# A change to a kernel

A Trainium2 kernel in Tile for eight cores. Each change is traced through the code before it is run; then its result is given, and at the end why.

## The inputs

From the reference program:

~~~python
kernel_name = 'mk_macaron_d1_jaxref_r8_b5c540'
~~~

The reference program's inputs, by name, type and shape, before any split over the cores:

~~~text
L0_attn_hidden_states: bfloat16 [2, 1024, 128]
L0_attn_in_proj_w: bfloat16 [128, 512]
L0_attn_conv_w: bfloat16 [256, 4]
L0_attn_conv_b: bfloat16 [256]
L0_attn_x_proj_w: bfloat16 [256, 96]
L0_attn_dt_proj_w: bfloat16 [64, 256]
L0_attn_dt_bias: bfloat16 [256]
L0_attn_A_log: bfloat16 [256, 16]
L0_attn_D_param: bfloat16 [256]
L0_attn_out_proj_w: bfloat16 [256, 128]
L0_ffn_Wg: bfloat16 [128, 8]
L0_ffn_bg: bfloat16 [8]
L0_ffn_W1: bfloat16 [8, 128, 512]
L0_ffn_b1: bfloat16 [8, 512]
L0_ffn_W2: bfloat16 [8, 512, 128]
L0_ffn_b2: bfloat16 [8, 128]
L0_ffn_gamma: bfloat16 [128]
L0_ffn_beta: bfloat16 [128]
~~~

## The kernel

This version passes the check below. Lines that stand in the diff are not repeated here, as marked.

~~~python
import concourse.bass as bass
from concourse import mybir
AF = mybir.ActivationFunctionType
OP = mybir.AluOpType
AX = mybir.AxisListType
BF = mybir.dt.bfloat16
F32 = mybir.dt.float32
T = 256
E, C, DFF = 8, 4, 512
DI, DN, DTR = 256, 16, 64
GRP = [list(range(8))]
def input_shard_spec():
    return {}
def kernel(tc, ins, outs):
    nc = tc.nc
    out = outs[0]
    i = {k.replace("L0_attn_", "a_").replace("L0_ffn_", "f_"): v for k, v in ins.items()}
    pid = nc.partition_id()
    with (
        tc.sbuf_pool(name="sb", bufs=1) as sb,
        tc.sbuf_pool(name="wk", bufs=2) as wk,
        tc.sbuf_pool(name="hb", bufs=4) as hbp,
        tc.psum_pool(name="pa", bufs=2) as pa,
        tc.psum_pool(name="pb", bufs=3) as pb,
        tc.psum_pool(name="pc", bufs=1) as pc,
    ):
        V, S, G, P = nc.vector, nc.scalar, nc.gpsimd, nc.tensor
        def bc(ap, shape):
            return ap.to_broadcast(shape)
        alog = sb.tile([128, 2, DN], BF, name="alog")
        S.dma_start(out=alog[:], in_=i["a_A_log"][:, :].rearrange("(t p) n -> p t n", p=128))
        xs = sb.tile([128, 2, 128], BF, name="xs")
        xh = sb.tile([3, 128], BF, name="xh")
        xall = i["a_hidden_states"][:, :, :].flatten_outer_dims()
        nc.sync.dma_start(out=xs[:], in_=xall[bass.ds(pid * T, T), :].rearrange("(p b) d -> p b d", b=2))
        w1 = sb.tile([128, E, DFF], BF, name="w1")
        w1b = sb.tile([128, E, DFF], BF, name="w1b")
        w1p = sb.tile([128, E, DFF], BF, name="w1p")
        w2 = sb.tile([128, E, C, 128], BF, name="w2")
        wg_b = sb.tile([128, E], BF, name="wg_b")
        bg_b = sb.tile([128, E], BF, name="bg_b")
        def ld_w1(q, es):
            q.dma_start(out=w1[:, es, :], in_=i["f_W1"][es, :, :].rearrange("e d f -> d e f"))
        def ld_w1b(q, es):
            q.dma_start(out=w1b[:, es, :], in_=i["f_W1"][es, 127, :].partition_broadcast(128))
        def ld_w2(q, es):
# ... lines 47 to 65 stand in the diff
        eps = sb.tile([128, 1], F32, name="eps")
        V.memset(eps[:], 1e-5)
        ones = sb.tile([128, 512], BF, name="ones")
        V.memset(ones[:], 1.0)
        m8 = sb.tile([128, 8], F32, name="m8")
        V.memset(m8[:], 1.0)
        V.memset(m8[:, 0:1], 0.0)
        V.memset(m8[:, 4:5], 0.0)
        xt1 = sb.tile([128, 2, 128], BF, name="xt1")
        V.memset(xt1[96:128], 1.0)
        xth = sb.tile([128, 4], BF, name="xth")
        V.memset(xth[96:128], 1.0)
        xt2 = sb.tile([128, 2, 128], BF, name="xt2")
        V.memset(xt2[96:128], 1.0)
        own = sb.tile([128, 1], F32, name="own")
        V.tensor_copy(own[:], m8[:, bass.ds(pid, 1)])
        wrm = pb.tile([128, 512], F32, name="wrm", tag="b")
        for k in range(10):
            P.matmul(wrm[:], lhsT=ones[:, 0:128], rhs=ones[:], start=True, stop=True)
        vec_b = sb.tile([128, 3, 2], BF, name="vec_b")
        gb_b = sb.tile([128, 2, 128], BF, name="gb_b")
        b2_b = sb.tile([E, 128], BF, name="b2_b")
        G.dma_start(out=gb_b[:, 0, :], in_=i["f_gamma"][:].partition_broadcast(128))
        G.dma_start(out=gb_b[:, 1, :], in_=i["f_beta"][:].partition_broadcast(128))
        G.dma_start(out=b2_b[:], in_=i["f_b2"][:, :])
        for k, nm in enumerate(("a_conv_b", "a_dt_bias", "a_D_param")):
            G.dma_start(out=vec_b[:, k, :], in_=i[nm][:].rearrange("(t p) -> p t", p=128))
        xw = sb.tile([128, 2, DTR + 2 * DN], BF, name="xw")
        nc.sync.dma_start(out=xw[:], in_=i["a_x_proj_w"][:, :].rearrange("(t p) n -> p t n", p=128))
        dtw = sb.tile([DTR, DI], BF, name="dtw")
        nc.sync.dma_start(out=dtw[:], in_=i["a_dt_proj_w"][:, :])
        inw = sb.tile([128, 2 * DI], BF, name="inw")
        nc.sync.dma_start(out=inw[:], in_=i["a_in_proj_w"][:, :])
        cw_b = sb.tile([128, DI, 4], BF, name="cw_b")
        nc.sync.dma_start(out=cw_b[:], in_=i["a_conv_w"][:, :].partition_broadcast(128))
        ow = sb.tile([128, 2, 128], BF, name="ow")
        nc.sync.dma_start(out=ow[:], in_=i["a_out_proj_w"][:, :].rearrange("(t p) n -> p t n", p=128))
        aexp = sb.tile([128, 2, DN], F32, name="aexp")
        dum = sb.tile([128, 1], F32, name="dum")
        def preload(func, dep):
            S.activation(dum[0:dep.shape[0]], dep, func, scale=0.0)
        preload(AF.Exp, eps[:])
        S.activation(aexp[:], alog[:], AF.Exp)
        preload(AF.Sqrt, aexp[:, 0, 0:1])
        def stats(srcs, n, np_, tag, after=None, late=False):
            st = wk.tile([128, n, 6], F32, name="st" + tag, tag="st" + tag)
            mv = wk.tile([128, n, 2], F32, name="mv" + tag, tag="mv" + tag)
            for s in range(n):
                V.bn_stats(st[0:np_, s, :], srcs[s])
            for s in range(n):
                V.bn_aggr(mv[0:np_, s, :], st[0:np_, s, :])
            sd = wk.tile([128, n], F32, name="sd" + tag, tag="sd" + tag)
            rs = wk.tile([128, n], F32, name="rs" + tag, tag="rs" + tag)
            S.activation(sd[0:np_], mv[0:np_, :, 1], AF.Sqrt, bias=eps[0:np_, 0:1])
            def recip():
                V.reciprocal(rs[0:np_], sd[0:np_])
            if after:
                preload(after, sd[0:np_, 0:1])
            if late:
                return mv, rs, recip
            recip()
            return mv, rs
        def ln_res(dst, src, n, np_, tag, res, tmp):
            mv, rs, recip = stats([src[:, s, :] for s in range(n)], n, np_, tag, late=True)
            for s in range(n):
                V.scalar_tensor_tensor(tmp[:, s, :], src[:, s, :], mv[0:np_, s, 0:1], gam[0:np_, 0, :], op0=OP.subtract, op1=OP.mult)
            recip()
            for s in range(n):
                V.scalar_tensor_tensor(dst[:, s, :], tmp[:, s, :], rs[0:np_, s:s + 1], res[:, s, :], op0=OP.mult, op1=OP.add)
        def norm(dst, src, mv, rs, s, np_=128):
            return V.tensor_scalar(dst, src, mv[0:np_, s, 0:1], rs[0:np_, s:s + 1], op0=OP.subtract, op1=OP.mult)
        def gate(l, n):
            t = lambda nm, w: wk.tile([128, n, w], F32, name=nm, tag=nm)
            mx = t("mx", 8)
            for s in range(n):
                V.max(mx[:, s, :], l[:, s, :])
            lm = t("lm", E)
            V.tensor_tensor(lm[:], l[:], bc(mx[:, :, 0:1], [128, n, E]), op=OP.subtract)
            th = t("th", E)
            S.activation(th[:], lm[:], AF.Tanh, scale=0.5)
            mk = t("mk", E)
            V.tensor_tensor(mk[:], l[:], bc(mx[:, :, 1:2], [128, n, E]), op=OP.is_ge)
            den = t("den", E)
            V.tensor_scalar(den[:], th[:], -1.0, 1.0, op0=OP.mult, op1=OP.add)
            V.reciprocal(den[:], den[:])
            ex = t("ex", E)
            V.scalar_tensor_tensor(ex[:], th[:], 1.0, den[:], op0=OP.add, op1=OP.mult)
            em = t("em", E)
            V.tensor_tensor(em[:], mk[:], ex[:], op=OP.mult)
            s1, s2 = t("s1", 1), t("s2", 1)
            V.tensor_reduce(s1[:, :, 0], ex[:], axis=AX.X, op=OP.add)
            V.tensor_reduce(s2[:, :, 0], em[:], axis=AX.X, op=OP.add)
            V.scalar_tensor_tensor(s2[:], s1[:], 1e-8, s2[:], op0=OP.mult, op1=OP.add)
            V.reciprocal(s2[:], s2[:])
            cw = t("cw", E)
            V.tensor_tensor(cw[:], em[:], bc(s2[:], [128, n, E]), op=OP.mult)
            return cw
        def w1_expert(dst, e, rhs):
            for c in range(C):
# ... lines 165 to 264 stand in the diff
                P.transpose(ohp[:], ohs[:], idf[:])
                self.o = wk.tile([3, 128], F32, name="oho", tag="oho")
                V.tensor_copy(self.o[:], ohp[:])
        wgf = sb.tile([128, E], F32, name="wgf")
        bgf = sb.tile([128, E], F32, name="bgf")
# ... lines 270 to 293 stand in the diff
        xhres = sb.tile([3, 128], F32, name="xhres")
# ... lines 295 to 309 stand in the diff
            V.tensor_tensor(dst.rearrange("p n (a b) -> p n a b", b=2), bc(idb[:].rearrange("p (a b) -> p a b", b=2).unsqueeze(1), [128, n, 64, 2]),
# ... lines 311 to 350 stand in the diff
        xmp = pb.tile([128, 3, 128], BF, name="xmp", tag="b")
        xT = sb.tile([128, 4 + T], BF, name="xT")
        n1 = wk.tile([128, 2, 128], F32, name="n1", tag="n1")
        nh = wk.tile([3, 2, 128], F32, name="nh", tag="nh")
        xmh = sb.tile([3, 128], BF, name="xmh")
        ln_res(nh[:, 1:2, :], halo.o[:].unsqueeze(1), 1, 3, "h", xhres[:].unsqueeze(1), nh[:, 0:1, :])
        ln_res(x1, acc1, 2, 128, "a", xres, n1)
        mvh, rsh = stats([nh[:, 1, :]], 1, 3, "h")
        norm(xmh[:], nh[:, 1, :], mvh, rsh, 0, 3)
        mv, rs = stats([x1[:, s, :] for s in range(2)], 2, 128, "a", after=AF.Silu)
        for s in range(2):
            norm(xm[:, s, :], x1[:, s, :], mv, rs, s)
            P.transpose(xmp[:, s, :], xm[:, s, :], idb[:])
        P.transpose(xmp[:, 2, 0:3], xmh[:], idb[0:3, 0:3])
        xTs = xT[:, 4:4 + T].rearrange("p (t s) -> p s t", s=2)
        V.tensor_scalar(xT[:, 1:4], xmp[:, 2, 0:3], own[:, 0:1], None, op0=OP.mult)
        xc = V.tensor_copy(xTs, xmp[:, 0:2, :])
        with tc.issue_after(xc.ins):
            diag(diagA[:, 1], DN, aneg2[:, 1])
        zp = pb.tile([128, 2, T], F32, name="zp", tag="b")
        for t in range(2):
            P.matmul(zp[:, t, :], lhsT=inw[:, DI + t * 128:DI + (t + 1) * 128], rhs=xT[:, 4:4 + T], start=True, stop=True)
        sz = sb.tile([128, 2, T], BF, name="sz")
        S.activation(sz[:], zp[:], AF.Silu)
        up = [pb.tile([128, T], F32, name=f"up{t}", tag="b") for t in range(2)]
        u = sb.tile([128, 2, T], BF, name="u")
        for t in range(2):
            for k in (3, 2, 1, 0):
                P.matmul(up[t][:], lhsT=wk4[:, k, t * 128:(t + 1) * 128], rhs=xT[:, 1 + k:1 + k + T], start=(k == 3), stop=(k == 0))
            S.activation(u[:, t, :], up[t][:], AF.Silu, bias=vec[:, 0, t:t + 1])
        preload(AF.Softplus, u[:, 1, T - 1:T])
        dt = sb.tile([128, 2, T], BF, name="dt")
        for t in range(2):
            dtp = pb.tile([128, T], F32, name="dtp", tag="b")
            for k in range(2):
                P.matmul(dtp[:], lhsT=wdt[:, k, t * 128:(t + 1) * 128], rhs=u[:, k, :], start=(k == 0), stop=(k == 1))
            S.activation(dt[:, t, :], dtp[:], AF.Softplus, bias=vec[:, 1, t:t + 1])
        preload(AF.Exp, dt[:, 1, T - 1:T])
        dtu = sb.tile([128, 2, T], BF, name="dtu")
        dtuT = sb.tile([128, 2, 2, 128], BF, name="dtuT")
        cum = sb.tile([128, 2, T], BF, name="cum")
        hs = sb.tile([128, 2, DN, T], BF, name="hs")
        hc = sb.tile([128, 2, DN, T], BF, name="hc")
        ec = sb.tile([128, 2, 4, 4, T], BF, name="ec")
        crep = sb.tile([128, T], BF, name="crep")
# ... lines 396 to 402 stand in the diff
            for t in range(2):
                P.matmul(btp[:, b, :], lhsT=u[:, t, b * 128:(b + 1) * 128], rhs=xw[:, t, DTR:DTR + DN], start=(t == 0), stop=(t == 1))
        V.tensor_copy(bT[:], bc(btp[:].unsqueeze(3), [128, 2, DN, 2]))
        for b in range(2):
            diag(dB[:, b, 0:8], 8, bT[:, b, 0:8])
            G.tensor_tensor(dB[:, b, 8:16], bc(idb[:].unsqueeze(1), [128, 8, 128]), bc(bT[:, b, 8:16, 0:1], [128, 8, 128]), op=OP.mult)
        bcp = pb.tile([128, T], F32, name="bcp", tag="b")
# ... lines 410 to 416 stand in the diff
        def exp_dA(t, g):
            for h in range(2):
                n0 = 4 * g + 2 * h
                ap = pb.tile([128, 2, T], F32, name="ap", tag="b")
                for k in range(2):
                    P.matmul(ap[:, k, :], lhsT=diagA[:, t, n0 + k, :], rhs=dt[:, t, :], start=True, stop=True)
                S.activation(dA[:, t, n0:n0 + 2, 1:T], ap[:, :, 1:T], AF.Exp)
        db = {}
        ns = lambda g: slice(4 * g, 4 * g + 4)
        def mm_db(t, g):
            db[t, g] = pa.tile([128, 4, T], F32, name="db", tag="a")
            for h in range(2):
                for b in range(2):
                    P.matmul(db[t, g][:, 2 * h:2 * h + 2, b * 128:(b + 1) * 128], lhsT=dtuT[:, t, b, :],
                             rhs=dB[:, b, 4 * g + 2 * h:4 * g + 2 * h + 2, :], start=True, stop=True)
        def scan(t, g):
            fl = lambda a: a.rearrange("p n t -> p (n t)")
            V.tensor_tensor_scan(fl(hs[:, t, ns(g), :]), fl(dA[:, t, ns(g), :]), fl(db[t, g][:]), 0.0, op0=OP.mult, op1=OP.add)
        def ec_(eng, t, c):
            eng.tensor_tensor(ec[:, t, c], ec[:, t, c], bc(crep[:].unsqueeze(1), [128, 4, T]), op=OP.mult)
        def hc_(eng, t, g):
            eng.tensor_tensor(hc[:, t, ns(g), :], hs[:, t, ns(g), :], bcast[:, ns(g), :], op=OP.mult)
        def cum_(t):
            V.tensor_tensor_scan(cum[:, t, :], ones[:, 0:T], dt[:, t, :], 0.0, op0=OP.mult, op1=OP.add)
# ... lines 441 to 450 stand in the diff
                ep = pb.tile([128, 2, T], F32, name="ep", tag="b")
                q = 2 * (c // 2) + b
# ... lines 453 to 464 stand in the diff
                dup = pc.tile([128, 2, 128], BF, name="dup", tag="c")
                for b in range(2):
                    P.transpose(dup[:, b, :], dtu[:, t, b * 128:(b + 1) * 128], idb[:])
# ... lines 468 to 479 stand in the diff
                if j == 3:
                    V.tensor_copy(snd[:, 0, 0], hs[:, 0, :, T - 1])
                    S.activation(pz[:], pz[:], AF.Exp)
                    V.tensor_scalar(snd[:, 1], pz[:], own[:, 0:1], None, op0=OP.mult)
                if j == 6:
                    V.tensor_copy(snd[:, 0, 1, 0:12], hs[:, 1, 0:12, T - 1])
                if j + 2 < 8:
                    exp_dA(*seq[j + 2])
                exp_E(*seq[j])
                if j < 6:
                    ec_(G, *seq[j])
                if j in (1, 3, 5):
                    c_copy(j // 2)
                if j == 6:
                    c_copy(3)
                if j == 2:
                    hc_(G, 0, 0)
                if j + 2 < 8:
                    mm_db(*seq[j + 2])
            V.tensor_copy(snd[:, 0, 1, 12:16], hs[:, 1, 12:16, T - 1])
        preload(AF.Sqrt, ec[:, 1, 3, 3, T - 1:T])
        with tc.collective(replica_groups=GRP, shared_outs=[gat[:, 3:11, :]], sems=1) as cc:
# ... lines 502 to 509 stand in the diff
        for t, g in seq:
            if (t, g) != (0, 0):
                hc_(V, t, g)
            y_sum(t, g)
        ec_(V, 1, 2)
        ec_(V, 1, 3)
        rec = sb.tile([128, 3, 64], F32, name="rec")
        hin = sb.tile([128, 32], F32, name="hin")
        with tc.high_priority():
            V.tensor_copy(rec[:], gat[:, bass.ds(pid, 3), :])
            V.tensor_tensor(hin[:], rec[:, 0, 0:32], rec[:, 1, 32:64], op=OP.mult)
            V.tensor_tensor(hin[:], hin[:], rec[:, 1, 0:32], op=OP.add)
            V.tensor_tensor(hin[:], hin[:], rec[:, 2, 32:64], op=OP.mult)
            hib = sb.tile([128, 2, 8, DN], BF, name="hib")
            wide = lambda a: bc(a.rearrange("p (t n) -> p t n", t=2).unsqueeze(2), [128, 2, 8, DN])
            V.tensor_tensor(hib[:], wide(hin[:]), wide(rec[:, 2, 0:32]), op=OP.add)
            wp = pc.tile([128, 8, 4, 8], F32, name="wp", tag="c")
            for t in range(2):
                P.matmul(wp[:, 4 * t:4 * t + 4].rearrange("p q r k -> p (q r k)"), lhsT=hib[:, t].rearrange("p k n -> p (k n)"), rhs=idb[:], start=True, stop=True)
            V.tensor_tensor(w32[:].rearrange("p q (r x) -> p q r x", x=40)[:, :, :, 0:8], wp[:],
                            bc(m16o[:].unsqueeze(1).unsqueeze(1), [128, 8, 4, 8]), op=OP.mult)
        yg = sb.tile([128, 2, T], BF, name="yg")
        for t in range(2):
            for r in range(4):
                for q in range(4):
                    c, k = jmap[t, q, r]
                    P.matmul(yp[t][32 * q:32 * q + 32, :], lhsT=w32[:, 4 * t + q, 32 * r:32 * r + 32], rhs=ec[:, t, c, k, :],
                             start=False, stop=False, skip_group_check=True, tile_position=(0, 32 * q))
            P.matmul(yp[t], lhsT=idb[:], rhs=du[:, t, :], start=False, stop=True, skip_group_check=True)
            V.tensor_tensor(yg[:, t, :], yp[t], sz[:, t, :], op=OP.mult)
        op = pc.tile([128, 2, 128], F32, name="op", tag="c")
        for s in range(2):
            for t in range(2):
                P.matmul(op[:, s, :], lhsT=yg[:, t, s::2], rhs=ow[:, t, :], start=(t == 0), stop=(t == 1))
        x2 = sb.tile([128, 2, 128], F32, name="x2")
# ... lines 545 to 552 stand in the diff
        for s in range(2):
            norm(xn[:, s, :], x2[:, s, :], mv, rs, s)
            P.transpose(xtp[:, s, :], xn[:, s, :], idf[:])
        xr2 = sb.tile([128, 2, 128], F32, name="xr2")
        G.tensor_tensor(xr2[:], x2[:], bc(gam[:, 1, :].unsqueeze(1), [128, 2, 128]), op=OP.add)
        acc2 = sb.tile([128, 2, 128], F32, name="acc2")
        moe(xn, xtp, xt2, 2, acc2, 0)
        yo = sb.tile([128, 2, 128], BF, name="yo")
        n2 = wk.tile([128, 2, 128], F32, name="n2", tag="n1")
        ln_res(yo, acc2, 2, 128, "a", xr2, n2)
        fin = sb.tile([128, 8, 256], BF, name="fin")
        with tc.collective(replica_groups=GRP, shared_outs=[fin[:]], sems=1) as cc:
            (recv,) = cc.sems
            inc = cc.remote_dma_broadcast_einops(fin[:], yo[:].rearrange("p s d -> p (s d)"), remote_sem=recv, repeat="R p f -> S p R f")
            cc.wait_inc(recv, inc, acquire=[fin[:]])
        nc.sync.dma_start(out=out[:, :, :].rearrange("b (r p s) d -> p (b r) (s d)", r=4, s=2), in_=fin[:])
~~~

## The check

Each version is built for the chip and then run in the instruction-level simulator with its race detector on. The run must end, and the outputs must be finite and agree with the reference within bounds. A version can fail by a data race, a semaphore race, a deadlock, NaN or inf, wrong values, a read of memory that it has not written, or a refusal by the build. The simulator fills memory that was never written with NaN and refuses most reads of bytes that still belong to an earlier tile. Tile gives a tile its slot at its first write; tiles of one tag take their slots in the order in which the code first writes them, while other ready work may be reordered; a deadlock over slots is found when the kernel is built.

## Change 1, to the kernel above

~~~diff
--- before.py
+++ after.py
@@ -47,19 +47,18 @@
             q.dma_start(out=w2[:, es, :, :], in_=i["f_W2"][es, :, :].rearrange("e (p c) d -> p e c d", c=C))
         e0, e1 = slice(0, 1), slice(1, 2)
         ld_w1(S, e0)
+        nc.sync.dma_start(out=xh[:], in_=xall[bass.ds(((pid + 7) % 8) * T + (T - 3), 3), :])
         ld_w1b(nc.sync, e0)
+        nc.sync.dma_start(out=w1p[127:128, :, :], in_=i["f_b1"][:, :].unsqueeze(0))
         ld_w1(nc.sync, e1)
-        nc.sync.dma_start(out=w1p[127:128, :, :], in_=i["f_b1"][:, :].unsqueeze(0))
         ld_w1b(nc.sync, e1)
         G.dma_start(out=wg_b[:], in_=i["f_Wg"][:, :])
         G.dma_start(out=bg_b[:], in_=i["f_bg"][:].partition_broadcast(128))
-        nc.sync.dma_start(out=xh[:], in_=xall[bass.ds(((pid + 7) % 8) * T + (T - 3), 3), :])
-        ld_w2(nc.sync, slice(0, 2))
-        for g in range(1, 4):
-            es = slice(2 * g, 2 * g + 2)
-            ld_w1(nc.sync, es)
-            ld_w1b(nc.sync, es)
-            ld_w2(nc.sync, es)
+        for g in range(4):
+            if g < 3:
+                ld_w1(nc.sync, slice(2 * g + 2, 2 * g + 4))
+                ld_w1b(nc.sync, slice(2 * g + 2, 2 * g + 4))
+            ld_w2(nc.sync, slice(2 * g, 2 * g + 2))
         idf = sb.tile([128, 128], F32, name="idf")
         G.memset(idf[:], 0.0)
         G.affine_select(out=idf[:], in_=idf[:], compare_op=OP.not_equal, fill=1.0, base=0, pattern=[[-1, 128]], channel_multiplier=1)
@@ -165,100 +164,110 @@
                 P.matmul(dst(c), lhsT=w1p[:, e, c::C], rhs=rhs, start=True, stop=True)
         hps = {}
         def moe(xn, xtp, xt, n, acc, warm, prep=None, halo=None):
-            xc = V.tensor_copy(xt[0:127], xtp[0:127, 0:2, :])
+            V.tensor_copy(xt[0:127], xtp[0:127, 0:2, :])
             xtf = wk.tile([128, n, 128], F32, name="xtf", tag="xtf")
             S.activation(xtf[:, 0:2, :], xtp[:, 0:2, :], AF.Copy)
             if halo:
-                with tc.issue_after(xc.ins):
-                    xhp = halo.norm()
-                    V.tensor_copy(xth[0:127, 0:3], xhp[0:127, 0:3])
-                    V.tensor_copy(xtf[:, 2, :], xhp[:])
+                V.tensor_copy(xth[0:127, 0:3], halo.xt[0:127, 0:3])
+                V.tensor_copy(xtf[:, 2, :], halo.xt[:])
             rhs = xt[:].rearrange("p s t -> p (s t)")
             hp = {}
             def w1m(e):
-                hp[e] = pa.tile([128, C, T], F32, name="hp", tag="a")
-                w1_expert(lambda c: hp[e][:, c, :], e, rhs)
-            w1m(0)
-            lg = pc.tile([128, n, E], F32, name="lg", tag="c")
-            for s in range(n):
-                P.matmul(lg[:, s, :], lhsT=xtf[:, s, :], rhs=wgf[:], start=True, stop=True)
-            l = wk.tile([128, n, E], F32, name="l", tag="l")
-            V.tensor_tensor(l[:], lg[:], bc(bgf[:].unsqueeze(1), [128, n, E]), op=OP.add)
-            cw = gate(l, n)
-            ct = last = None
-            hs = {}
-            for e in range(E):
-                if e > 0:
-                    w1m(e)
+                if e < E:
+                    hp[e] = pa.tile([128, C, T], F32, name="hp", tag="a")
+                    w1_expert(lambda c: hp[e][:, c, :], e, rhs)
+            with tc.manual_schedule(engines={mybir.EngineType.PE}):
+                w1m(0)
+                lg = pc.tile([128, n, E], F32, name="lg", tag="c")
+                for s in range(n):
+                    P.matmul(lg[:, s, :], lhsT=xtf[:, s, :], rhs=wgf[:], start=True, stop=True)
+                w1m(1)
+                l = wk.tile([128, n, E], F32, name="l", tag="l")
+                V.tensor_tensor(l[:], lg[:], bc(bgf[:].unsqueeze(1), [128, n, E]), op=OP.add)
+                cw = gate(l, n)
+                ct = last = None
+                hs = {}
+                for e in range(E):
+                    hs[e] = hbp.tile([128, C, T], BF, name="h", tag="h")
+                    S.activation(hs[e][:], hp[e][:], AF.Gelu)
+                    w1m(e + 2)
+                    if halo and e == 6:
+                        halo.w1(1)
+                    yp = pb.tile([128, 2, 128], F32, name="yp", tag="b")
+                    for s in range(2):
+                        for c in range(C):
+                            P.matmul(yp[:, s, :], lhsT=hs[e][:, c, s * 128:(s + 1) * 128], rhs=w2[:, e, c, :], start=(c == 0), stop=(c == C - 1))
+                    for s in range(2):
+                        if e == 0:
+                            V.tensor_scalar(acc[:, s, :], yp[:, s, :], cw[:, s, e:e + 1], None, op0=OP.mult)
+                        else:
+                            last = V.scalar_tensor_tensor(acc[:, s, :], yp[:, s, :], cw[:, s, e:e + 1], acc[:, s, :], op0=OP.mult, op1=OP.add)
+                    if prep:
+                        if last is None:
+                            prep(e)
+                        else:
+                            with tc.issue_after(last.ins):
+                                prep(e)
+                    if e == 3:
+                        ctp = pc.tile([E, n, 128], F32, name="ctp", tag="c")
+                        for s in range(n):
+                            P.transpose(ctp[:, s, :], cw[:, s, :], idf[:])
+                        ct = wk.tile([E, n, 128], BF, name="ct", tag="ct")
+                        V.tensor_copy(ct[:], ctp[:])
+                    if e == 4:
+                        b2t = pc.tile([128, 2, 128], F32, name="b2t", tag="c")
+                        for s in range(2):
+                            P.matmul(b2t[:, s, :], lhsT=ct[:, s, :], rhs=b2_b[:], start=True, stop=True)
+                        V.tensor_tensor(acc[:], acc[:], b2t[:], op=OP.add)
+                        if halo:
+                            halo.cw(cw)
+                    if halo and e == 5:
+                        halo.w1(0)
+                    if halo and e == 6:
+                        halo.w2(0, ct)
+                fin = hs[E - 1]
                 if halo:
-                    halo.w1(e)
-                hs[e] = hbp.tile([128, C, T], BF, name="h", tag="h")
-                S.activation(hs[e][:], hp[e][:], AF.Gelu)
-                if halo and e % 4 == 3:
-                    halo.gelu(e // 4, cw)
-                yp = pb.tile([128, 2, 128], F32, name="yp", tag="b")
-                for s in range(2):
+                    halo.w2(1, ct)
+                    with tc.issue_after(halo.last.ins):
+                        preload(AF.Sqrt, fin[:, C - 1, T - 1:T])
+                    halo.out()
+                else:
+                    preload(AF.Sqrt, fin[:, C - 1, T - 1:T])
+                if warm:
+                    wrm = pc.tile([128, 512], F32, name="wrm", tag="c")
+                    for k in range(warm):
+                        P.matmul(wrm[:], lhsT=fin[:, 0, 0:128], rhs=ones[:], start=True, stop=True)
+        class Halo:
+            parts = (range(0, 6), range(6, 8))
+            def __init__(self, mv, rs):
+                norm(xnh[0:3], xh[:], mv, rs, 0, 3)
+                self.xt = pc.tile([128, 128], F32, name="xhp", tag="c")
+                P.transpose(self.xt[:], xnh[:], idf[:])
+                self.hw = {}
+            def cw(self, cw):
+                cd = wk.tile([3, E, 3], F32, name="cd", tag="cd")
+                V.tensor_tensor(cd[:], bc(cw[0:3, 2, :].unsqueeze(2), [3, E, 3]), bc(idf[0:3, 0:3].unsqueeze(1), [3, E, 3]), op=OP.mult)
+                cbp = pc.tile([128, E, 3], F32, name="cbp", tag="c")
+                P.matmul(cbp[:].rearrange("p e t -> p (e t)"), lhsT=onef[:], rhs=cd[:].rearrange("p e t -> p (e t)"), start=True, stop=True)
+                self.cb = wk.tile([128, E, 3], F32, name="cb", tag="cb")
+                V.tensor_copy(self.cb[:], cbp[:])
+            def w1(self, k):
+                es = self.parts[k]
+                hh = pc.tile([128, len(es), C, 3], F32, name="hh", tag="c")
+                for j, e in enumerate(es):
+                    w1_expert(lambda c: hh[:, j, c, :], e, xth[:, 0:3])
+                hg = wk.tile([128, len(es), C, 3], BF, name="hg", tag=f"hg{k}")
+                self.last = S.activation(hg[:], hh[:], AF.Gelu)
+                self.hw[k] = wk.tile([128, len(es), C, 3], BF, name="hw", tag=f"hw{k}")
+                V.tensor_tensor(self.hw[k][:], hg[:], bc(self.cb[:, es[0]:es[-1] + 1, :].unsqueeze(2), [128, len(es), C, 3]), op=OP.mult)
+            def w2(self, k, ct):
+                if k == 0:
+                    self.oh = pb.tile([128, 3], F32, name="oh", tag="b")
+                    P.matmul(self.oh[:], lhsT=b2_b[:], rhs=ct[:, 2, 0:3], start=True, stop=False)
+                for j, e in enumerate(self.parts[k]):
                     for c in range(C):
-                        P.matmul(yp[:, s, :], lhsT=hs[e][:, c, s * 128:(s + 1) * 128], rhs=w2[:, e, c, :], start=(c == 0), stop=(c == C - 1))
-                for s in range(2):
-                    if e == 0:
-                        V.tensor_scalar(acc[:, s, :], yp[:, s, :], cw[:, s, e:e + 1], None, op0=OP.mult)
-                    else:
-                        last = V.scalar_tensor_tensor(acc[:, s, :], yp[:, s, :], cw[:, s, e:e + 1], acc[:, s, :], op0=OP.mult, op1=OP.add)
-                if prep:
-                    if last is None:
-                        prep(e)
-                    else:
-                        with tc.issue_after(last.ins):
-                            prep(e)
-                if e == 2:
-                    ctp = pc.tile([E, n, 128], F32, name="ctp", tag="c")
-                    for s in range(n):
-                        P.transpose(ctp[:, s, :], cw[:, s, :], idf[:])
-                    ct = wk.tile([E, n, 128], BF, name="ct", tag="ct")
-                    V.tensor_copy(ct[:], ctp[:])
-                    b2t = pc.tile([128, 2, 128], F32, name="b2t", tag="c")
-                    for s in range(2):
-                        P.matmul(b2t[:, s, :], lhsT=ct[:, s, :], rhs=b2_b[:], start=True, stop=True)
-                    V.tensor_tensor(acc[:], acc[:], b2t[:], op=OP.add)
-            if halo:
-                halo.w2(ct)
-            preload(AF.Sqrt, hs[E - 1][:, C - 1, T - 1:T])
-            wrm = pc.tile([128, 512], F32, name="wrm", tag="c")
-            for k in range(warm):
-                P.matmul(wrm[:], lhsT=hs[E - 1][:, 0, 0:128], rhs=ones[:], start=True, stop=True)
-        class Halo:
-            def __init__(self):
-                self.hh = {}
-                self.hw = {}
-            def norm(self):
-                mvh, rsh = stats([xh[:]], 1, 3, "h", after=AF.Gelu)
-                norm(xnh[0:3], xh[:], mvh, rsh, 0, 3)
-                xhp = pc.tile([128, 128], F32, name="xhp", tag="c")
-                P.transpose(xhp[:], xnh[:], idf[:])
-                return xhp
-            def w1(self, e):
-                if e % 4 == 0:
-                    self.hh[e // 4] = pc.tile([128, 4, C, 3], F32, name="hh", tag="c")
-                w1_expert(lambda c: self.hh[e // 4][:, e % 4, c, :], e, xth[:, 0:3])
-            def gelu(self, k, cw):
-                hg = wk.tile([128, 4, C, 3], BF, name="hg", tag="hg")
-                S.activation(hg[:], self.hh[k][:], AF.Gelu)
-                if k == 0:
-                    cd = wk.tile([3, E, 3], F32, name="cd", tag="cd")
-                    V.tensor_tensor(cd[:], bc(cw[0:3, 2, :].unsqueeze(2), [3, E, 3]), bc(idf[0:3, 0:3].unsqueeze(1), [3, E, 3]), op=OP.mult)
-                    cbp = pc.tile([128, E, 3], F32, name="cbp", tag="c")
-                    P.matmul(cbp[:].rearrange("p e t -> p (e t)"), lhsT=onef[:], rhs=cd[:].rearrange("p e t -> p (e t)"), start=True, stop=True)
-                    self.cb = wk.tile([128, E, 3], F32, name="cb", tag="cb")
-                    V.tensor_copy(self.cb[:], cbp[:])
-                self.hw[k] = wk.tile([128, 4, C, 3], BF, name="hw", tag="hw")
-                V.tensor_tensor(self.hw[k][:], hg[:], bc(self.cb[:, 4 * k:4 * k + 4, :].unsqueeze(2), [128, 4, C, 3]), op=OP.mult)
-            def w2(self, ct):
-                self.oh = pc.tile([128, 3], F32, name="oh", tag="c")
-                P.matmul(self.oh[:], lhsT=b2_b[:], rhs=ct[:, 2, 0:3], start=True, stop=False)
-                for e in range(E):
-                    for c in range(C):
-                        P.matmul(self.oh[:], lhsT=w2[:, e, c, :], rhs=self.hw[e // 4][:, e % 4, c, :], start=False, stop=(e == E - 1 and c == C - 1))
+                        P.matmul(self.oh[:], lhsT=w2[:, e, c, :], rhs=self.hw[k][:, j, c, :], start=False, stop=(e == E - 1 and c == C - 1))
+            def out(self):
                 ohs = wk.tile([128, 3], F32, name="ohs", tag="ohs")
                 V.tensor_copy(ohs[:], self.oh[:])
                 ohp = pc.tile([3, 128], F32, name="ohp", tag="c")
@@ -270,24 +279,30 @@
         onef = sb.tile([3, 128], F32, name="onef")
         xnh = sb.tile([128, 128], F32, name="xnh")
         def w1_sub(eng, es):
-            eng.tensor_tensor(w1p[0:127, es], w1[0:127, es], w1b[0:127, es], op=OP.subtract)
+            return eng.tensor_tensor(w1p[0:127, es], w1[0:127, es], w1b[0:127, es], op=OP.subtract)
+        G.memset(xnh[:], 0.0)
+        gat = sb.tile([128, 11, 64], F32, name="gat")
+        G.memset(gat[:, 0:3, :], 0.0)
+        w32 = sb.tile([128, 8, 160], BF, name="w32")
+        G.memset(w32[:], 0.0)
+        dA = sb.tile([128, 2, DN, T], F32, name="dA")
+        G.memset(dA[:, :, :, 0:1], 0.0)
         mv, rs = stats([xs[:, 0, :], xs[:, 1, :]], 2, 128, "a")
+        mvh, rsh = stats([xh[:]], 1, 3, "h", after=AF.Gelu)
         xn = wk.tile([128, 2, 128], F32, name="xn", tag="xn")
         xtp = pb.tile([128, 2, 128], F32, name="xtp", tag="b")
         for s in range(2):
             nrm = norm(xn[:, s, :], xs[:, s, :], mv, rs, s)
             P.transpose(xtp[:, s, :], xn[:, s, :], idf[:])
         with tc.issue_after(nrm.ins):
+            halo = Halo(mvh, rsh)
             w1_sub(V, e0)
             V.tensor_copy(wgf[:], wg_b[:])
             V.tensor_copy(bgf[:], bg_b[:])
         V.memset(onef[:], 1.0)
-        G.memset(xnh[:], 0.0)
-        w1_sub(G, e1)
-        for e in range(2, E):
-            w1_sub(G, slice(e, e + 1))
+        for e in (2, 3, 4, 6):
+            wsub = w1_sub(G, slice(e, e + 1))
         idb = sb.tile([128, 128], BF, name="idb")
-        id32 = sb.tile([128, 32], BF, name="id32")
         m16 = sb.tile([128, 8], F32, name="m16")
         gam = sb.tile([128, 2, 128], F32, name="gam")
         xres = sb.tile([128, 2, 128], F32, name="xres")
@@ -295,15 +310,13 @@
         vec = sb.tile([128, 3, 2], F32, name="vec")
         aneg = sb.tile([128, 2, DN], F32, name="aneg")
         diagA = sb.tile([128, 2, DN, 128], BF, name="diagA")
-        selA = sb.tile([128, 2, 4, 8, DN], BF, name="selA")
+        selA = w1[:].rearrange("p e f -> p (e f)").rearrange("p (t j n) -> p t j n", t=2, n=DN)
+        dB = w1b[:].rearrange("p e f -> p (e f)").rearrange("p (b n j) -> p b n j", b=2, n=DN)
         xb4 = sb.tile([128, 2, 4, 32], BF, name="xb4")
         xc8 = sb.tile([128, 2, 8, DN], BF, name="xc8")
         wk4 = sb.tile([128, 4, DI], BF, name="wk4")
         xwT = sb.tile([DTR, 2, 128], BF, name="xwT")
         wdt = sb.tile([128, 2, DI], BF, name="wdt")
-        dA = sb.tile([128, 2, DN, T], F32, name="dA")
-        gat = sb.tile([128, 11, 64], F32, name="gat")
-        w32 = sb.tile([128, 8, 160], BF, name="w32")
         m16o = sb.tile([128, 8], F32, name="m16o")
         aneg2 = sb.tile([128, 2, DN, 2], BF, name="aneg2")
         def diag(dst, n, src2):
@@ -311,40 +324,39 @@
                             bc(src2.unsqueeze(2), [128, n, 64, 2]), op=OP.mult)
         def prep(e):
             if e == 0:
+                w1_sub(V, e1)
                 V.tensor_copy(idb[:], idf[:])
                 V.tensor_scalar(gam[:], gb_b[:], 0.5, None, op0=OP.mult)
                 V.tensor_scalar(aneg[:], aexp[:], -1.0, None, op0=OP.mult)
                 V.tensor_copy(aneg2[:], bc(aneg[:].unsqueeze(3), [128, 2, DN, 2]))
-                G.tensor_tensor(wk4[:], bc(inw[:, 0:DI].unsqueeze(1), [128, 4, DI]), cw_b[:].rearrange("p c k -> p k c"), op=OP.mult)
-                G.tensor_tensor(xhres[:], xh[:], gam[0:3, 1, :], op=OP.add)
-                G.tensor_tensor(xres[:], xs[:], bc(gam[:, 1, :].unsqueeze(1), [128, 2, 128]), op=OP.add)
+                with tc.issue_after(wsub.ins):
+                    G.tensor_tensor(xhres[:], xh[:], gam[0:3, 1, :], op=OP.add)
+                    G.tensor_tensor(xres[:], xs[:], bc(gam[:, 1, :].unsqueeze(1), [128, 2, 128]), op=OP.add)
+                    G.tensor_tensor(wk4[:], bc(inw[:, 0:DI].unsqueeze(1), [128, 4, DI]), cw_b[:].rearrange("p c k -> p k c"), op=OP.mult)
+                    G.tensor_copy(xb4[:], bc(xw[:, :, DTR:].unsqueeze(2), [128, 2, 4, 32]))
+                    G.tensor_copy(xc8[:], bc(xw[:, :, DTR + DN:].unsqueeze(2), [128, 2, 8, DN]))
+                    for t in range(2):
+                        G.tensor_tensor(selA[:, t], bc(idb[:].unsqueeze(2), [128, 128, DN]), bc(aneg2[:, t, :, 0].unsqueeze(1), [128, 128, DN]), op=OP.mult)
             if e == 1:
-                V.tensor_reduce(id32[:], idf[:].rearrange("p (q c) -> p c q", q=4), axis=AX.X, op=OP.max)
+                w1_sub(V, slice(5, 6))
                 V.tensor_copy(vec[:], vec_b[:])
             if e == 2:
-                diag(diagA[:, 0], DN, aneg2[:, 0])
                 xwp = pc.tile([DTR, 2, 128], BF, name="xwp", tag="c")
                 for t in range(2):
                     P.transpose(xwp[:, t, :], xw[:, t, 0:DTR], idb[:])
                 S.activation(xwT[:], xwp[:], AF.Copy)
+                w1_sub(V, slice(7, 8))
             if e == 3:
                 V.tensor_reduce(m16[:], idf[:].rearrange("p (k n) -> p k n", n=16), axis=AX.X, op=OP.max)
                 V.tensor_scalar(m16o[:], m16[:], own[:, 0:1], None, op0=OP.mult)
-                G.memset(dA[:, :, :, 0:1], 0.0)
-                G.memset(gat[:, 0:3, :], 0.0)
-                G.memset(w32[:], 0.0)
-                G.tensor_copy(xb4[:], bc(xw[:, :, DTR:].unsqueeze(2), [128, 2, 4, 32]))
-                G.tensor_copy(xc8[:], bc(xw[:, :, DTR + DN:].unsqueeze(2), [128, 2, 8, DN]))
-                for t in range(2):
-                    G.tensor_tensor(selA[:, t].rearrange("p r k n -> p (r k) n"), bc(id32[:].unsqueeze(2), [128, 32, DN]),
-                                    bc(aneg[:, t, :].unsqueeze(1), [128, 32, DN]), op=OP.mult)
+            if e == 4:
+                diag(diagA[:, 0], DN, aneg2[:, 0])
             if e == 5:
                 wdp = pc.tile([128, 2, DI], F32, name="wdp", tag="c")
                 for t in range(2):
                     P.matmul(wdp[:, t, :], lhsT=xwT[:, t, :], rhs=dtw[:], start=True, stop=True)
                 S.activation(wdt[:], wdp[:], AF.Copy)
         acc1 = sb.tile([128, 2, 128], F32, name="acc1")
-        halo = Halo()
         moe(xn, xtp, xt1, 3, acc1, 14, prep, halo)
         x1 = sb.tile([128, 2, 128], F32, name="x1")
         xm = sb.tile([128, 2, 128], BF, name="xm")
@@ -396,7 +408,6 @@
         du = sb.tile([128, 2, T], BF, name="du")
         bcast = sb.tile([128, DN, T], BF, name="bcast")
         bT = sb.tile([128, 2, DN, 2], BF, name="bT")
-        dB = sb.tile([128, 2, DN, 128], BF, name="dB")
         jmap = {}
         btp = pc.tile([128, 2, DN], F32, name="btp", tag="c")
         for b in range(2):
@@ -410,7 +421,6 @@
         for t in range(2):
             P.matmul(bcp[:], lhsT=xb4[:, t].rearrange("p a b -> p (a b)"), rhs=u[:, t, :], start=(t == 0), stop=(t == 1))
         bcr = sb.tile([128, T], BF, name="bcr")
-        V.tensor_copy(bcr[:], bcp[:])
         crp = pb.tile([128, T], F32, name="crp", tag="b")
         for t in range(2):
             P.matmul(crp[:], lhsT=xc8[:, t].rearrange("p a b -> p (a b)"), rhs=u[:, t, :], start=(t == 0), stop=(t == 1))
@@ -441,10 +451,9 @@
         def c_copy(g):
             for h in range(2):
                 bp = pb.tile([128, 2, T], F32, name="bp", tag="b")
-                row = 32 * ((2 * g + h) % 4)
                 for k in range(2):
                     n = DN + 4 * g + 2 * h + k
-                    P.matmul(bp[:, k, :], lhsT=bc(id32[row:row + 32, n:n + 1], [32, 128]), rhs=bcr[row:row + 32, :], start=True, stop=True)
+                    P.matmul(bp[:, k, :], lhsT=bc(idb[:, n:n + 1], [128, 128]), rhs=bcr[:], start=True, stop=True)
                 S.activation(bcast[:, 4 * g + 2 * h:4 * g + 2 * h + 2, :], bp[:], AF.Copy)
         def exp_E(t, c):
             for b in range(2):
@@ -453,12 +462,15 @@
                 for k in range(2):
                     r = 2 * (c % 2) + k
                     jmap[t, q, r] = (c, 2 * b + k)
-                    P.matmul(ep[:, k, :], lhsT=selA[32 * q:32 * q + 32, t, r].rearrange("p k n -> p (k n)"), rhs=cum[32 * q:32 * q + 32, t, :], start=True, stop=True)
+                    P.matmul(ep[:, k, :], lhsT=selA[:, t, 32 * q + 8 * r:32 * q + 8 * r + 8].rearrange("p k n -> p (k n)"), rhs=cum[:, t, :], start=True, stop=True)
                 S.activation(ec[:, t, c, 2 * b:2 * b + 2], ep[:], AF.Exp)
         seq = [(t, g) for t in range(2) for g in range(4)]
         snd = sb.tile([128, 2, 2, DN], F32, name="snd")
         pz = sb.tile([128, 2, DN], F32, name="pz")
         with tc.manual_schedule(engines={mybir.EngineType.PE, mybir.EngineType.Activation, mybir.EngineType.DVE, mybir.EngineType.Pool}):
+            wrm = pc.tile([128, 512], F32, name="wrm", tag="c")
+            for k in range(6):
+                P.matmul(wrm[:], lhsT=u[:, 1, 0:128], rhs=ones[:], start=True, stop=True)
             exp_dA(0, 0)
             for t in range(2):
                 V.tensor_tensor(dtu[:, t, :], dt[:, t, :], u[:, t, :], op=OP.mult)
@@ -468,12 +480,13 @@
                 V.tensor_copy(dtuT[:, t], dup[:])
             mm_db(0, 0)
             exp_dA(0, 1)
-            V.tensor_copy(crep[:], crp[:])
-            cum_(0)
             mm_db(0, 1)
             for j in range(8):
                 scan(*seq[j])
                 if j == 0:
+                    cum_(0)
+                    V.tensor_copy(crep[:], crp[:])
+                    V.tensor_copy(bcr[:], bcp[:])
                     cum_(1)
                     G.tensor_tensor(du[:], u[:], bc(vec[:, 2, :].unsqueeze(2), [128, 2, T]), op=OP.mult)
                     G.tensor_tensor(pz[:], aneg[:], bc(cum[:, :, T - 1:T], [128, 2, DN]), op=OP.mult)
@@ -502,8 +515,7 @@
             (recv,) = cc.sems
             inc = cc.remote_dma_broadcast_einops(gat[:, 3:11, :], snd[:].rearrange("p a t n -> p (a t n)"), remote_sem=recv, repeat="R p f -> S p R f")
             cc.wait_inc(recv, inc, acquire=[gat[:, 3:11, :]])
-        yps = pa.tile([128, 2, 512], F32, name="yps", tag="a")
-        yp = [yps[:, t, 0:T] for t in range(2)]
+        yp = [pa.tile([128, T], F32, name=f"yps{t}", tag="a")[:] for t in range(2)]
         def y_sum(t, g):
             for k in range(4):
                 P.matmul(yp[t], lhsT=idb[:], rhs=hc[:, t, 4 * g + k, :], start=(4 * g + k == 0), stop=False, skip_group_check=True)
@@ -545,8 +557,7 @@
         wrm = pb.tile([128, 512], F32, name="wrm", tag="b")
         for k in range(7):
             P.matmul(wrm[:], lhsT=yg[:, 1, 0:128], rhs=ones[:], start=True, stop=True)
-        for s in range(2):
-            V.tensor_tensor(x2[:, s, :], x1[:, s, :], op[:, s, :], op=OP.add)
+        V.tensor_tensor(x2[:], x1[:], op[:], op=OP.add)
         mv, rs = stats([x2[:, s, :] for s in range(2)], 2, 128, "a", after=AF.Gelu)
         xn = wk.tile([128, 2, 128], F32, name="xn", tag="xn")
         xtp = pb.tile([128, 2, 128], F32, name="xtp2", tag="b")
~~~

### Trace

1. Hunks in order.
   - DMA order on the sync queue: `xh`, `w1p[127:128]`, `w1`, `w1b` and `w2` loads are moved.
   - `moe`: PE under `tc.manual_schedule`, `w1m(e)` issued two experts ahead (tag "a", 2 slots), and `ctp`, `b2t` and the halo pieces placed at e = 3 to 6 (tag "c", 1 slot).
   - `Halo`: split into parts of 6 and 2 experts. `xhp` is made in `__init__`, and `oh` moves to tag "b".
   - Setup: the memsets of `gat`, `w32` and `dA` move up; `w1_sub` on Pool covers only experts 2, 3, 4 and 6.
   - `selA` becomes a view of `w1`, `dB` a view of `w1b`; `id32` goes.
   - `prep`: gains `w1_sub(V, ...)` for experts 1, 5 and 7, and writes `selA` at e = 0.
   - Later: `c_copy` and `exp_E` contract over 128 rows, there is a `wrm` warm-up in tag "c", `bcr` and `crep` copies move to j = 0, and `yps` becomes two tiles in tag "a". The `x2` add is merged into one instruction.

2. Sync loads. The new loop gives g = 0: `w1`/`w1b` for 2:4 and `w2` for 0:2; g = 1: 4:6 and 2:4; g = 2: 6:8 and 4:6; g = 3: only `w2` 6:8. With the e0 and e1 loads above it, all eight experts of `w1`, `w1b` and `w2` are loaded. Each load comes before its uses in the code, so Tile's read-after-write tracking covers them.

3. PSUM total. Tag "a": 2 slots of `[128, C, T]` F32 = 4 KiB = 2 banks each, 4 banks. Tag "b": 3 banks. Tag "c": 1 bank. That is 8 of 8, unchanged. The new `hh` for part 0 is 6·4·3·4 = 288 bytes and fits one bank. SBUF shrinks: `dB` (8192 bytes) and `selA` (2048 bytes) no longer have their own tiles.

4. Tag "c" order within the first `moe`: `xhp`, `lg`, `xwp` (e = 2), `ctp` (3), `b2t`, `cbp` (4), `wdp`, `hh` (5), `hh` (6), `ohp`, `wrm`. Could the single slot lock up under the fixed PE order? `lg` needs `xhp` released, which happens at `V.tensor_copy(xtf[:, 2, :], halo.xt[:])`, and `lg` needs that copy anyway. Each later tile's reader on V or S depends only on PE work issued earlier. `hh` part 0 is read by a Gelu, then `hh` part 1 follows. No cycle appears here.

5. Tag "b" around `oh`: at e = 6 `yp` takes a slot, `oh` takes another and is held through `halo.w2(1, ct)`, and `yp` for e = 7 takes the third. Three slots suffice. Tag "a": `w1m(e + 2)` needs `hp[e]` released by `S.activation(hs[e][:], hp[e][:], AF.Gelu)`, issued just before it. `w1m(8)` and `w1m(9)` are stopped by `if e < E`.

6. Who writes `w1p` before each `w1m` reads it? `w1_expert` reads `lhsT=w1p[:, e, c::C]`, all 128 partitions. The writers are the DMA of row 127 (`out=w1p[127:128, :, :]`) and `w1_sub`, which writes `w1p[0:127, es]`. By trace order:
   - before `moe`: `w1_sub(V, e0)`, then `for e in (2, 3, 4, 6): wsub = w1_sub(G, ...)`; the old `w1_sub(G, e1)` is removed.
   - in `moe`: `w1m(0)`, the `lg` matmuls, `w1m(1)`, then the loop.
   - in the loop at e = 0: Gelu, `w1m(2)`, the `yp` matmuls, and then `prep(0)`, whose first line is `w1_sub(V, e1)`.

7. Is expert 1 really unwritten at `w1m(1)`? `e1` is `slice(1, 2)`. The printed setup block holds no other subtraction for it, and `prep(0)` is called only after the e = 0 accumulations. So `w1m(1)` is traced ahead of the only writer of `w1p[0:127, 1]`. Tile derives its dependencies from access history as traced: the matmul has no writer to wait for on those 127 rows, and the later subtraction gets a write-after-read wait on the matmul.

   The fixed PE order confirms it. `w1m(1)` precedes the `yp` matmuls of e = 0, and `prep(0)`'s V write must wait for `w1m(1)` to finish reading. No schedule can place the write first. For c = 0 to 3 the stationary operand `w1p[:, 1, c::4]` holds 127 rows of never-written SBUF, which the simulator fills with NaN. The result would go to `hp[1]`, through Gelu, into `hs[1]` and then `acc1`.

8. The same question for the others. `w1m(5)` is issued at e = 3 and its writer at `prep(1)`; `w1m(7)` is issued at e = 5 and its writer at `prep(2)`. Experts 2, 3, 4 and 6 are written before `moe`. Expert 1 is the only one read ahead of its writer. The second `moe` call would find all rows written.

9. Aliasing of `selA` on `w1`. The view has 2·128·16 = 4096 elements per partition, as has `w1` (8·512). `selA[:, 0]` covers experts 0 to 3 and `selA[:, 1]` covers 4 to 7. `prep(0)` writes both halves by `G.tensor_tensor(selA[:, t], ...)`. After that, `prep(1)` traces `w1_sub(V, slice(5, 6))` and `prep(2)` traces `w1_sub(V, slice(7, 8))`, which read `w1[0:127, 5]` and `w1[0:127, 7]`.

   Expert 5 is flat 2560 to 3071, that is `selA[:, 1, 32:64]`. Tile orders these as reads after the Pool write, so no race arises. But the values are the identity times `aneg2` in place of weights, mostly zeros, so experts 5 and 7 would be finite and wrong in both `moe` calls. This is a second, independent fault, met later than step 7.

10. `dB` on `w1b`: the writes to `dB` come after the first `moe`, and the last `w1b` read is `prep(2)`. This closes by trace order.

11. `xnh`: `G.memset(xnh[:], 0.0)` now precedes `Halo(mvh, rsh)`, whose `norm` writes rows 0:3 before the transpose. `mvh, rsh` come from `stats` called above it. The class body is defined before the call. Closed.

12. `exp_E`: `selA[:, t, 32*q + 8*r : +8]` gives 8·16 = 128 columns, each nonzero only at partition j, times `cum[:, t, :]` over 128 rows: the same sums as the old 32-row slices. `c_copy` uses `idb[:, n:n + 1]` with n from 16 to 31, contracted over all of `bcr`, matching row n as one of the repeated copies. `bcr` is written at j = 0 and `c_copy` first runs at j = 1. `crep` is likewise written at j = 0, before `ec_(G, ...)` in that trip.

13. `yps` as two tiles in tag "a": each starts its own bank at `4 * g + k == 0`. The eight `db` tiles are written earlier and released by their scans. Both slots free up in turn, so this holds.

14. Weighing. The read of `w1p[0:127, 1]` by `w1m(1)` before its only writer is certain on every schedule and comes early in the first `moe`. The overwritten weights of experts 5 and 7 would give wrong values, but later. NaN in the results would be a consequence of the first read. The forecast is a read of memory that was never written.

Verdict before the run: it reads memory that it has not written, or goes out of bounds (chance of passing: 2 in 100).

### Result

The version read memory that it had not written, or went out of bounds.

~~~text
concourse.bass_interp.WorkerFailure: Worker process crashed during simulation: 1 (exit code 1), 2 (exit code 1), 3 (exit code 1), 4 (exit code 1), 5 (exit code 1), 6 (exit code 1), 7 (exit code 1), 8 (exit code 1)
Worker 1 raised RuntimeError: Attempt to read data for sbuf tensor w1p_126 (id: 11) accessed memory that's partially uninitialized
(The other workers' errors are in this exception's `raised`, and on stderr.)
~~~

## Trying a fix

Steps 6 and 7 found this fault. The message's `w1p_126` (id 11) is, by its name, the tile `w1p`, read by `w1m(1)` before `w1_sub(V, e1)` in `prep(0)` fills rows 0 to 126. Step 9's overwriting of `w1` by `selA` is mended too.

~~~diff
--- before.py
+++ after.py
@@ -300,4 +300,5 @@
             V.tensor_copy(wgf[:], wg_b[:])
             V.tensor_copy(bgf[:], bg_b[:])
+            w1_sub(V, e1)
         V.memset(onef[:], 1.0)
         for e in (2, 3, 4, 6):
@@ -325,5 +326,4 @@
         def prep(e):
             if e == 0:
-                w1_sub(V, e1)
                 V.tensor_copy(idb[:], idf[:])
                 V.tensor_scalar(gam[:], gb_b[:], 0.5, None, op0=OP.mult)
@@ -336,6 +336,4 @@
                     G.tensor_copy(xb4[:], bc(xw[:, :, DTR:].unsqueeze(2), [128, 2, 4, 32]))
                     G.tensor_copy(xc8[:], bc(xw[:, :, DTR + DN:].unsqueeze(2), [128, 2, 8, DN]))
-                    for t in range(2):
-                        G.tensor_tensor(selA[:, t], bc(idb[:].unsqueeze(2), [128, 128, DN]), bc(aneg2[:, t, :, 0].unsqueeze(1), [128, 128, DN]), op=OP.mult)
             if e == 1:
                 w1_sub(V, slice(5, 6))
@@ -347,4 +345,6 @@
                 S.activation(xwT[:], xwp[:], AF.Copy)
                 w1_sub(V, slice(7, 8))
+                for t in range(2):
+                    G.tensor_tensor(selA[:, t], bc(idb[:].unsqueeze(2), [128, 128, DN]), bc(aneg2[:, t, :, 0].unsqueeze(1), [128, 128, DN]), op=OP.mult)
             if e == 3:
                 V.tensor_reduce(m16[:], idf[:].rearrange("p (k n) -> p k n", n=16), axis=AX.X, op=OP.max)
~~~

Expert 1 is now subtracted before `moe`, and experts 5 and 7 at e = 1 and 2, before `w1m(5)` at e = 3 and `w1m(7)` at e = 5. `selA` is written after the last read of `w1` and long before `exp_E`. No tile is added. With `bcp` and `crp` held into j = 0, one tag "b" slot serves `ap`, which ScalarE releases. A hidden scheduling fault in the new PE order is the main remaining risk. Chance of passing: 80 in 100.

The patched version passed the check.

The run confirms the patch as a whole in the simulator; the patched version was not run on a chip. The patch cures the fault: rows 0 to 126 of expert 1 are written before `w1m(1)`. It gives up `selA` written in `prep(0)`. Its first half covers experts 0 to 3 and could have stayed there. No run tested the `selA` move alone. `w1_sub(G, e1)`, as before the change, would also serve expert 1.

## Why change 1 failed

A matmul's read has to follow, in traced order, a write of every byte that it takes. The rule comes from the code's order and Tile's access tracking, and the simulator's check enforces it. Before the change `w1_sub(G, e1)` stood ahead of `moe`. A chip would be harmed too: the matmuls would use whatever bytes lay in those rows (not run on a chip).

The trace in hindsight. The forecast was right; steps 6 and 7 decided it, and "partially uninitialized" fits one row written and 127 not. The recounts hold: 288 bytes for the first `hh`, 4096 elements for `selA`, experts 5 and 7 read at e = 3 and e = 5. Step 9's second fault was never seen in a run, since the earlier stop hides it. The patched version lacks it: its `selA` writes stand in `prep(2)`, after the subtraction of expert 7. Its pass, in the simulator, also agrees with the closures of steps 4, 5 and 10 to 13, most of whose lines it leaves unchanged.

To carry over. When a change issues a consumer earlier, as `w1m(e + 2)` does, or lays a new tile over an old one, list the writer of each part of the tile in traced order and check that it precedes the first read of that part, and that the last read precedes the overlay's first write.
